# A change to a kernel

A Trainium2 kernel in raw Bass. Each change is traced through the code before it is run; then its result is given, and at the end why.

## The inputs

From the reference program:

~~~python
kernel_name = 'mk_gnn_preln_d4_gnn_r8_98f856'
~~~

The reference program's inputs, by name, type and shape:

~~~text
x: float32 [6250, 256]
src: int32 [100000]
dst: int32 [100000]
edge_type_11: int32 [100000]
L0_gnn_W_l: float32 [256, 256]
L0_gnn_W_r: float32 [256, 256]
L0_gnn_att: float32 [4, 64]
L0_gnn_bias: float32 [256]
L0_gnn_W1: float32 [256, 256]
L0_gnn_b1: float32 [256]
L0_gnn_W2: float32 [256, 256]
L0_gnn_b2: float32 [256]
L0_gnn_gamma1: float32 [256]
L0_gnn_beta1: float32 [256]
L0_gnn_gamma2: float32 [256]
L0_gnn_beta2: float32 [256]
L1_gnn_weight: float32 [256, 256]
L1_gnn_bias: float32 [256]
L1_gnn_alpha: float32 [11, 1]
L2_gnn_W1_msg: float32 [256, 256]
L2_gnn_b1_msg: float32 [256]
L2_gnn_W1_self: float32 [256, 256]
L2_gnn_b1_self: float32 [256]
L2_gnn_W2_msg: float32 [256, 256]
L2_gnn_b2_msg: float32 [256]
L2_gnn_W2_self: float32 [256, 256]
L2_gnn_b2_self: float32 [256]
L3_gnn_W_u: float32 [8, 256]
L3_gnn_b_u: float32 [8]
L3_gnn_W_v: float32 [8, 256]
~~~

## The kernel

This version passes the check below. Parts that the changes do not touch are left out, as marked.

~~~python
from contextlib import ExitStack
import numpy as np
import concourse.bass as bass
from concourse import mybir
F32 = mybir.dt.float32
I32 = mybir.dt.int32
BF16 = mybir.dt.bfloat16
ALU = mybir.AluOpType
ACT = mybir.ActivationFunctionType
AX = mybir.AxisListType
P = 128
N, D, E = (6250, 256, 100000)
NT = -(-N // P)
NP = NT * P
# ... lines 15 to 19 left out
S = 2 * NV
# ... lines 21 to 35 left out
GT = 7
# ... lines 37 to 42 left out
        self.sem, self.base = (sem, 0)
class U:
    def __init__(self, val, c):
        self.val, self.c = (val, c)
class Turn:
    def __init__(self, val, c, total, inside):
        self.val, self.c, self.total, self.inside = val, c, total, inside
    def has(self, lag):
        return self.inside or 0 <= self.c - lag < self.total
    def at(self, lag):
        return U(self.val - lag, self.c - lag)
def turns(eng, total, body, lag, steady=None, written_out=False):
# ... lines 55 to 70 left out
def build(nc, t, out):
    with ExitStack() as top:
        made = {}
        def own(name):
            made[name] = made.get(name, 0) + 1
            return name if made[name] == 1 else f'{name}_{made[name]}'
        def sb(name, shape, dt=F32, ctx=top):
            return ctx.enter_context(nc.sbuf_tensor(own(name), shape, dt))
        def bank(name, ctx):
            return ctx.enter_context(nc.psum_tensor(own(name), [P, 512], F32))
        def sem(name):
            return top.enter_context(nc.semaphore(name))
        A = sb('regionA', [P, NT * 264])
        B = sb('regionB', [P, NT * 266])
        C = sb('regionC', [P, NT * 264])
# ... lines 86 to 95 left out
        A256, B256, C256 = (tiles(A, D), tiles(B, D), tiles(C, D))
        ident = sb('ident', [P, P])
# ... lines 98 to 108 left out
        deg = sb('deg', [P, NT])
# ... lines 110 to 114 left out
        T0, T1, T2, T3 = (dram(f'table{i}', [NP, D]) for i in range(4))
# ... lines 116 to 125 left out
        x_d = dram('x_kept', [NP, D])
# ... lines 127 to 129 left out
        s_st = Count(sem('s_st'))
        s_back = Count(sem('s_back'))
        s_zero = Count(sem('s_zero'))
        s_x = [sem(f's_x{g}') for g in range(GT)]
        own_v, own_a, own_p = (sem(f's_own_{k}') for k in 'vap')
        src_full = [sem(f's_src_full{b}') for b in (0, 1)]
        src_free = [sem(f's_src_free{b}') for b in (0, 1)]
        tr_full = [sem(f's_tr_full{b}') for b in (0, 1)]
        lhs_full = [sem(f's_lhs_full{b}') for b in (0, 1)]
        mid_full = [sem(f's_mid_full{b}') for b in (0, 1)]
        act_full = [sem(f's_act_full{b}') for b in (0, 1)]
        res_full = [sem(f's_res_full{b}') for b in (0, 1)]
# ... lines 142 to 147 left out
        aux_full = [sem(f's_aux_full{b}') for b in (0, 1)]
# ... lines 149 to 153 left out
        s_units = Count(sem('s_units'))
        ring_free = [sem(f's_ring_free{b}') for b in range(RG)]
        hot_ready = [sem(f's_hot_ready{b}') for b in (0, 1)]
        s_add = Count(sem('s_add'))
# ... lines 158 to 164 left out
        def at_tile(view, v):
            return view[:, bass.ds(v, 1), :].rearrange('p a c -> p (a c)')
        def load(sp, dst, src, **kw):
            sp.dma_start(dst, src, **kw).then_inc(s_in.sem, 16)
            s_in.base += 16
        def loaded(eng):
            eng.wait_ge(s_in.sem, s_in.base)
        def phase():
            return nc.Block()
# ... lines 174 to 177 left out
        with ExitStack() as ctx:
# ... lines 179 to 201 left out
            with phase() as block:
                @block.sync
                def _(sp):
# ... lines 205 to 222 left out
                    sp.dma_start(step_d, rrow.rearrange('p c e -> p (c e)')).then_inc(s_st.sem, 16)
                    sp.dma_start(dst_d, drowe.rearrange('p c e -> p (c e)')).then_inc(s_st.sem, 16)
                    sp.dma_start(et_d, et, allow_slow_non_contiguous=True).then_inc(s_st.sem, 16)
                    sp.wait_ge(src_free[0], 1)
                    sp.sem_inc(src_free[0], -1)
                    sp.dma_start(wgt_d, wgt).then_inc(s_st.sem, 16)
                    sp.dma_start(srccol_d, srccol).then_inc(s_st.sem, 16)
                    s_st.base += 16 * (2 * SB + 5)
                    sp.wait_ge(s_st.sem, s_st.base)
                    sp.wait_ge(s_in.sem, base_in + 32)
                @block.gpsimd
                def _(g):
                    g.memset(ident[:, :], 0.0).then_inc(own_p, 1)
# ... lines 236 to 241 left out
                    g.affine_select(out=ident[:, :], in_=ident[:, :], compare_op=ALU.not_equal, fill=1.0, base=0, pattern=[[-1, P]], channel_multiplier=1).then_inc(own_p, 1)
# ... lines 243 to 253 left out
                def _(v):
                    v.memset(B256[:, NT - 1, :], 0.0).then_inc(own_v, 1)
# ... lines 256 to 313 left out
                    for c in range(SB):
                        n = min(P, ET - c * P)
                        v.wait_ge(tr_full[1], 1)
                        v.sem_inc(tr_full[1], -1)
# ... lines 318 to 362 left out
                    v.sem_inc(lhs_full[0], 1)
                    for c in range(SB):
                        n = min(P, S - c * P)
                        v.wait_ge(tr_full[0], 1)
                        v.sem_inc(tr_full[0], -1)
# ... lines 368 to 375 left out
                def _(te):
                    te.wait_ge(src_full[0], 1)
                    te.sem_inc(src_full[0], -1)
                    for c in range(SB):
# ... lines 380 to 382 left out
                        te.transpose(pss[1][:, 0:P], srowe[:, c, :], ident[:, :])
                        te.transpose(pss[1][0:1, P:2 * P], ntf[:, c:c + 1], ident[:, :])
                        te.transpose(pss[1][0:1, 2 * P:3 * P], pair[:, c:c + 1], ident[:, :]).then_inc(tr_full[1], 1)
                    te.wait_ge(res_free[1], 1)
                    te.sem_inc(res_free[1], -1)
                    te.wait_ge(lhs_full[0], 1)
                    te.sem_inc(lhs_full[0], -1)
                    for c in range(SB):
                        if c:
                            te.wait_ge(res_free[0], 1)
                            te.sem_inc(res_free[0], -1)
                        te.transpose(pss[0][:, 0:P], rrow[:, c, :], ident[:, :])
                        te.transpose(pss[0][:, P:2 * P], srow[:, c, :], ident[:, :])
                        te.transpose(pss[0][:, 2 * P:3 * P], wrow[:, c, :], ident[:, :]).then_inc(tr_full[0], 1)
# ... lines 397 to 405 stand in the diff
                        def _(sp):
                            beside(sp)
                    @block.vector
# ... lines 409 to 417 stand in the diff
                        v.sem_inc(own_v, -1)
                        v.tensor_tensor(qo, me, mo, ALU.subtract).then_inc(own_v, 1)
                        v.wait_ge(own_v, 1)
                        v.sem_inc(own_v, -1)
                        v.tensor_tensor(me, me, mo, ALU.add).then_inc(own_v, 1)
                        v.wait_ge(own_v, 1)
                        v.sem_inc(own_v, -1)
                        v.tensor_tensor(qo, qo, qo, ALU.mult).then_inc(own_v, 1)
                        v.wait_ge(own_v, 1)
                        v.sem_inc(own_v, -1)
                        v.tensor_scalar(qo, qo, 0.25, None, ALU.mult).then_inc(own_v, 1)
# ... lines 429 to 443 left out
                    def _(a):
                        a.wait_ge(ping, 1)
                        a.sem_inc(ping, -1)
                        a.activation(rstd[:, :], rstd[:, :], ACT.Sqrt, bias=eps[:, 0:1]).then_inc(pong, 1)
        def dense_loop(nsrc, ncols, wload, pre, post, mid_bias=False, nrows=0, save=None, beside=None, self_stages=(), gpsimd=None, prepare=None, first_in=None):
            with ExitStack() as ctx:
                W = sb('weights', [P, max(2 * nsrc, 4 if mid_bias else 2), ncols], F32, ctx)
                rows = sb('bias_rows', [P, nrows, D], F32, ctx) if nrows else None
                mb = sb('mid_bias', [P, 2], F32, ctx) if mid_bias else None
                hs = sb('src_tile', [P, 2, nsrc, D], F32, ctx)
                hT = sb('src_tile_T', [P, 2, 2 * nsrc, P], F32, ctx)
                uT = sb('mid_T', [P, 2, 2, P], F32, ctx) if mid_bias else None
                psT = [bank(f'psT{b}', ctx) for b in (0, 1)]
                psO = [bank(f'psO{b}', ctx) for b in (0, 1)]
                psM = [bank(f'psM{b}', ctx) for b in (0, 1)]
                with phase() as block:
                    @block.sync
                    def _(sp):
                        if first_in:
                            first_in(sp)
                        wload(sp, W, rows, mb)
                        sp.wait_ge(s_in.sem, s_in.base)
                        sp.sem_inc(src_full[0], 1)
                        sp.sem_inc(aux_full[0], 1)
                        sp.sem_inc(aux_full[1], 1)
                        if save:
                            for g in range(GT):
                                sp.wait_ge(s_add.sem, 2 + (g + 1) * GT + s_add.base)
                                for table, view in save:
                                    sp.dma_start(table[g * GT * P:(g + 1) * GT * P, :].rearrange('(t p) c -> p t c', p=P), view[:, g * GT:(g + 1) * GT, :]).then_inc(s_st.sem, 16)
                                    s_st.base += 16
                            sp.wait_ge(s_st.sem, s_st.base)
                    @block.scalar
                    def _(a):
                        a.wait_ge(aux_full[1], 1)
                        a.sem_inc(aux_full[1], -1)
                        if beside:
                            beside(a)
                        def fill(u):
# ... lines 483 to 488 left out
                            pre(a, u, hs[:, b]).then_inc(hot_full[b], 1)
                        def copyT(u):
                            b = u.c % 2
                            a.wait_ge(tr_full[b], 1)
                            a.sem_inc(tr_full[b], -1)
                            a.activation(hT[:, b].rearrange('p k n -> p (k n)'), psT[b][:, 0:2 * nsrc * P], ACT.Copy).then_inc(lhs_full[b], 1)
# ... lines 495 to 516 left out
                    def _(te):
# ... lines 518 to 521 left out
                        def trans(u):
                            b = u.c % 2
                            te.wait_ge(hot_full[b], 1)
                            te.sem_inc(hot_full[b], -1)
                            for k in range(2 * nsrc):
                                x = te.transpose(psT[b][:, k * P:(k + 1) * P], hs[:, b, k // 2, k % 2 * P:(k % 2 + 1) * P], ident[:, :])
                            x.then_inc(tr_full[b], 1)
                        def midmm(u):
                            b = u.c % 2
                            te.wait_ge(lhs_full[b], 1)
                            te.sem_inc(lhs_full[b], -1)
# ... lines 533 to 537 left out
                        def mm(u):
                            b = u.c % 2
                            if uT is None:
                                te.wait_ge(lhs_full[b], 1)
                                te.sem_inc(lhs_full[b], -1)
# ... lines 543 to 548 left out
                            te.wait_ge(s_add.sem, u.val + 1 + s_add.base)
# ... lines 550 to 570 left out
                    def _(v):
                        v.wait_ge(aux_full[0], 1)
                        v.sem_inc(aux_full[0], -1)
                        v.sem_inc(s_add.sem, 2)
                        def use(u):
# ... lines 576 to 578 left out
                            post(v, u, psO[b], rows).then_inc(s_add.sem, 1)
# ... lines 580 to 593 left out
                        elif self_stages:
                            leak_, sum_, logit_ = self_stages
                            def leak(u):
                                leak_(v, u, rows)
                            def total(u):
                                sum_(v, u, rows)
# ... lines 600 to 615 left out
                        def _(g):
                            gpsimd(g, rows)
                s_add.base += NT + 2
        def ln_pre(view, keep=None):
            def pre(a, u, hs):
                scale, bias = (rstd[:, bass.ds(u.val, 1)], nmr[:, bass.ds(u.val, 1)])
                if keep is not None:
                    a.activation(at_tile(keep, u.val), at_tile(view, u.val), ACT.Relu, bias=bias, scale=scale)
                return a.activation(hs[:, 0, :], at_tile(view, u.val), ACT.Relu, bias=bias, scale=scale)
            return pre
        def bcast_row(ap):
            return ap.rearrange('(a n) -> a n', a=1).partition_broadcast(P).rearrange('q a n -> q (a n)')
        def kchunks(w):
            return w.rearrange('(k p) n -> p k n', p=P)
        def segment_softmax(LG, logits, heads, room, peak=None, beside=None, by_step=False):
            H = 4
# ... lines 632 to 642 left out
            with ExitStack() as ctx:
                carry = sb('carry', [P, SB, 3, H], F32, ctx)
                dstrow = sb('dstrow', [P, SB, P], F32, ctx)
                ps = [bank(f'ps_s{b}', ctx) for b in (0, 1)]
                psE = [bank(f'ps_e{b}', ctx) for b in (0, 1)]
                for h0 in range(0, heads, H):
                    mine = logits[:, :, h0:h0 + H]
                    with phase() as block:
                        @block.sync
                        def _(sp):
                            if h0 == 0:
                                load(sp, dstrow[:, :, :], dst_d.rearrange('p (c e) -> p c e', e=P))
                                if by_step:
                                    load(sp, valid, step_d.rearrange('p (c e) -> p c e', e=P))
                                    load(sp, etcol, et_d, allow_slow_non_contiguous=True)
                                loaded(sp)
                                sp.sem_inc(aux_full[0], 1)
# ... lines 660 to 716 left out
                        def _(v):
# ... lines 718 to 836 left out
                            for c in range(SB):
# ... lines 838 to 840 left out
                                v.tensor_copy(carry[:, c, :, :], ps[b][:, 0:3 * H].rearrange('p (k h) -> p k h', h=H)).then_inc(own_v, 1)
# ... lines 842 to 863 left out
                            for c in range(SB):
# ... lines 865 to 867 left out
                                v.tensor_copy(mine[:, c * P:(c + 1) * P, :], ps[b][:, 0:512].rearrange('p (h s) -> p s h', s=P)).then_inc(own_v, 1)
# ... lines 869 to 888 left out
                        def _(a):
                            if beside:
                                beside(a)
                            for h in range(H):
                                a.wait_ge(ping, 1)
                                a.sem_inc(ping, -1)
                                x = a.activation(RL[:, h], RL[:, h], ACT.Exp)
                            x.then_inc(hot_full[0], 1)
# ... lines 897 to 902 left out
        def add_visits(v, u, regs, acc, ps, width, nbank):
            nt = of_visits(v, node_of, u.val * VG, regs, NT - 1)
            for j in range(VG):
                v.wait_ge(step_full, 1)
                v.sem_inc(step_full, -1)
                v.wait_ge(s_add.sem, u.val * VG + (j + nbank) + s_add.base)
                dst_ = at_tile(acc, nt[j])
                v.tensor_tensor(dst_, dst_, ps[(u.c * VG + j) % nbank][:, 0:width], ALU.add).then_inc(s_add.sem, 1)
# ... lines 911 to 915 left out
        def s_add_start(v, nbank):
            v.sem_inc(s_add.sem, nbank)
        def landed_groups(sp, s_rows, used, unused, ring, behind, by, top, keep=None, kept=None):
# ... lines 919 to 941 left out
        def gather(g, table, rows_of, s_rows, ring, per, free, idx):
            wide = 2 * per
            steps = ET // wide
            def bring(u):
                at = u.c % ring * wide
                g.tensor_copy(idx[:, at:at + wide], gidx[:, bass.ds(u.val * wide, wide)]).then_inc(own_p, 1)
# ... lines 948 to 956 left out
            for t_ in turns(g, steps, ring, 1):
# ... lines 958 to 965 left out
        def plain_pass(name, table, room, acc, acc_flat, weighted, fold=None, own=None):
            NB, HB, LATE = (12, 4, 3)
            s_rows = plain_rows
            with ExitStack() as ctx:
                G = part(room, 0, [RG * EG, D])
                idx = sb('gather_rows', [P, 2 * RG * EG], I32, ctx)
                hot = sb('hot', [P, HB, GS, P], F32, ctx)
                wgt = sb('step_weights', [P, S], F32, ctx) if weighted else None
                banks = [bank(f'ps_p{i}', ctx) for i in range(NB // 2)]
                ps = [banks[i // 2][:, i % 2 * D:(i % 2 + 1) * D] for i in range(NB)]
                if fold:
                    parts = part(fold[1], 0, [2, CHAINS + 1, D])
# ... lines 978 to 984 stand in the diff
                    psW = bank('ps_own', ctx)
                def beside(u):
                    return u.c % 2 == 0 and (not isinstance(u.val, int) or u.val // 2 < NT)
                with phase() as block:
                    @block.sync
                    def _(sp):
                        if weighted:
                            load(sp, wgt[:, :], wgt_d)
                        if fold:
                            for b in (0, 1):
# ... lines 995 to 1001 stand in the diff
                            sp.sem_inc(aux_full[1], 1)
                        landed_groups(sp, s_rows, s_units, 0, RG, RG - 2, units_by, NU)
                    @block.scalar
                    def _(a):
                        def sums_in(u):
                            b = u.c // 2 % 2
                            if beside(u):
                                a.wait_ge(src_free[b], 1)
                                a.sem_inc(src_free[b], -1)
                                a.dma_start(parts[:, b, 0:CHAINS, :], scat.rearrange('(k n) c -> n k c', k=CHAINS)[bass.ds(u.val * (P // 2), P), :, :]).then_inc(s_load[b].sem, 16)
                        def own_fill(u):
                            if beside(u):
                                a.activation(h_tile[:, :], at_tile(own[0], u.val // 2), ACT.Copy).then_inc(mid_full[0], 1)
                        def own_copyT(u):
                            if beside(u):
                                a.wait_ge(tr_full[0], 1)
                                a.sem_inc(tr_full[0], -1)
                                a.activation(hT[:, :, :].rearrange('p k n -> p (k n)'), psH[:, 0:2 * P], ACT.Copy).then_inc(lhs_full[0], 1)
                        if own:
                            for t_ in turns(a, NU, 2, 1, steady=2 * (NT - 1), written_out=True):
# ... lines 1022 to 1025 left out
                        if fold:
                            for t_ in turns(a, 2 * NT, 4, 0, written_out=True):
                                sums_in(t_.at(0))
                    @block.gpsimd
                    def _(g):
                        gather(g, table, lambda k: G[:, k, :], s_rows, RG, EG, ring_free, idx)
                    @block.tensor
                    def _(te):
                        slots, groups = registers(te, f'slot_{name}', VG), registers(te, f'group_{name}', 1)
                        def multiply(u):
# ... lines 1036 to 1040 left out
                            te.wait_ge(s_add.sem, (u.val + 1) * VG + s_add.base)
# ... lines 1042 to 1045 left out
                            x.then_inc(s_units.sem, 1)
                        def own_trans(u):
                            if beside(u):
# ... lines 1049 to 1052 left out
                                x.then_inc(tr_full[0], 1)
                        def own_mm(u):
                            if beside(u):
                                te.wait_ge(lhs_full[0], 1)
                                te.sem_inc(lhs_full[0], -1)
# ... lines 1058 to 1060 left out
                        if own:
                            te.wait_ge(aux_full[1], 1)
                            te.sem_inc(aux_full[1], -1)
                            for t_ in turns(te, NU, 4, 1, steady=2 * (NT - 1), written_out=True):
# ... lines 1065 to 1069 left out
                        else:
                            if weighted:
                                te.wait_ge(aux_full[1], 1)
                                te.sem_inc(aux_full[1], -1)
                            for t_ in turns(te, NU, 2, 0, written_out=True):
                                multiply(t_.at(0))
                    @block.vector
                    def _(v):
                        regs = registers(v, f'nt_{name}', VG)
                        if weighted or fold or own:
                            v.wait_ge(aux_full[0], 1)
                            v.sem_inc(aux_full[0], -1)
                        if fold:
                            s_add_start(v, NB)
# ... lines 1084 to 1091 left out
                                for j in range(GS):
                                    x = one_hot(v, hot[:, b, j, :], u.val * GS + j)
                            x.then_inc(hot_full[b], 1)
                        def adds(u):
                            nt = of_visits(v, node_of, u.val * VG, regs, NT - 1)
                            v.wait_ge(s_units.sem, u.val + 1 + s_units.base)
                            for j in range(VG):
                                v.wait_ge(s_add.sem, u.val * VG + (j + NB) + s_add.base)
                                x = at_tile(acc, nt[j])
                                v.tensor_tensor(x, x, ps[(u.c * VG + j) % NB], ALU.add).then_inc(s_add.sem, 1)
                        def own_out(u):
# ... lines 1103 to 1109 stand in the diff
                                v.wait_ge(s_load[b].sem, u.val // 4 * 16 + 16 + s_load[b].base)
                                v.tensor_reduce(total, parts[:, b].rearrange('p k c -> p c k'), AX.X, ALU.add).then_inc(own_v, 1)
                        def fold_add(u):
                            if beside(u):
                                v.wait_ge(own_v, 1)
                                v.sem_inc(own_v, -1)
                                v.sem_inc(src_free[u.c // 2 % 2], 1)
                                v.wait_ge(s_add.sem, max(0, u.val + 1 - LATE) * VG + NB + s_add.base)
                                x = at_tile(acc, u.val // 2)
                                v.tensor_tensor(x, x, total, ALU.add).then_inc(own_v, 1)
                                v.wait_ge(own_v, 1)
                                v.sem_inc(own_v, -1)
                        if fold:
                            for b in (0, 1):
                                v.sem_inc(src_free[b], 1)
                            for t_ in turns(v, NU, 4, LATE, steady=2 * (NT - 1), written_out=True):
# ... lines 1126 to 1136 left out
                        elif own:
                            for t_ in turns(v, NU, 4, LATE, steady=2 * (NT - 1), written_out=True):
# ... lines 1139 to 1144 left out
            s_add.base += NV + NB
            s_units.base += NU
# ... lines 1147 to 1154 left out
        def attention_fetch0(LG, attc, room):
# ... lines 1156 to 1160 left out
            with ExitStack() as ctx:
# ... lines 1162 to 1167 left out
                with phase() as block:
                    @block.sync
                    def _(sp):
                        sp.wait_ge(ping, 1)
                        sp.sem_inc(ping, -1)
                        for h in range(HEADS0):
                            load(sp, attc[h % 2 * 64:h % 2 * 64 + 64, h // 2, h:h + 1], t['L0_gnn_att'][h:h + 1, :].rearrange('a c -> c a'), allow_slow_non_contiguous=True)
                        loaded(sp)
                        sp.sem_inc(pong, 1)
                        def keep(u, b):
                            sp.dma_start(Eb[bass.ds(u.val * 2, 2), :, :].rearrange('a p c -> p a c'), G[:, b * EG:(b + 1) * EG, :].rearrange('p (a k) c -> p a (k c)', k=2)).then_inc(s_keep[b].sem, 16)
                        def kept(u, b):
                            sp.wait_ge(s_keep[b].sem, (u.val - b) // RG0 * 16 + 16 + s_keep[b].base)
                        landed_groups(sp, s_rows, s_used, 0, RG0, RG0 // 2, visits_by, NV, keep, kept)
                    @block.gpsimd
                    def _(g):
                        gather(g, T0, lambda k: G[:, k, :], s_rows, RG0, EG, ring_free, idx)
                    @block.scalar
                    def _(a):
                        def rows_in(u):
# ... lines 1188 to 1192 left out
                            a.dma_start(rows_by[:, b, :], rrow_d[bass.ds(u.val * 2, GS), :].rearrange('(a q) e -> a (q e)', a=1).partition_broadcast(P).rearrange('p a e -> p (a e)')).then_inc(s_row_in[b], 16)
                        def copyF(u):
# ... lines 1195 to 1197 left out
                            a.activation(featT[:, b].rearrange('p k n -> p (k n)'), psF[b][:, :], ACT.Copy).then_inc(act_full[b], 1)
# ... lines 1199 to 1204 left out
                    def _(te):
# ... lines 1206 to 1226 left out
                        def logit(u):
# ... lines 1228 to 1237 left out
                            if u.c % VG == VG - 1:
                                x.then_inc(aux_full[gb], 1)
# ... lines 1240 to 1251 left out
                    def _(v):
# ... lines 1253 to 1285 left out
                        def leak(u):
                            b = u.c % 2
                            v.wait_ge(own_v, 1)
                            v.sem_inc(own_v, -1)
                            v.sem_inc(s_used.sem, 1)
                            v.scalar_tensor_tensor(out=feat[:, b, :], in0=feat[:, b, :], scalar=0.2, in1=feat[:, b, :], op0=ALU.mult, op1=ALU.max).then_inc(src_full[b], 1)
# ... lines 1292 to 1320 left out
        def attention_sum(name, LG, heads, head_major, extras, count, acc, acc_flat, room):
            NB = 4
# ... lines 1323 to 1326 left out
            with ExitStack() as ctx:
                minus = sb('minus_rel', [P, S], F32, ctx)
                ps = [bank(f'ps_p{i}', ctx) for i in range(NB)]
                with phase() as block:
                    @block.sync
                    def _(sp):
                        pairs = registers(sp, f'pair_in_{name}', VG)
                        def back(u):
                            b = u.c % LB
                            pair = of_visits(sp, pair_of, u.val * VG, pairs, PAIRS - 1)
                            sp.wait_ge(back_free[b], 1)
                            sp.sem_inc(back_free[b], -1)
                            for j in range(VG):
                                sp.dma_start(GL[:, b, j, :], Eb[bass.ds(pair[j], 1), :, :].rearrange('a p c -> p (a c)')).then_inc(s_back_in[b], 16)
                        for t_ in turns(sp, NU, LB, 0):
                            back(t_.at(0))
# ... lines 1343 to 1431 left out
        def grp(view, u, n=GT):
            return view[:, bass.ds(u.val * n, n), :]
        def column_norm(Y, gamma, beta, finish, scale_, gb, beside=None):
            with ExitStack() as ctx:
# ... lines 1436 to 1440 left out
                with phase() as block:
                    @block.sync
                    def _(sp):
                        load(sp, gb[:, 0, :], bcast_row(gamma))
                        load(sp, gb[:, 1, :], bcast_row(beta))
                        if beside:
                            beside(sp)
                        sp.wait_ge(s_in.sem, s_in.base)
                        sp.sem_inc(aux_full[0], 1)
                    @block.gpsimd
                    def _(g):
                        g.memset(ones[:, 0, :], 1.0).then_inc(own_p, 1)
                        g.wait_ge(own_p, 1)
                        g.sem_inc(own_p, -1)
                        g.affine_select(out=ones[:, 1, :], in_=ones[:, 0, :], compare_op=ALU.is_ge, fill=0.0, base=TAIL - 1, pattern=[[0, P]], channel_multiplier=-1).then_inc(own_p, 1)
                        g.wait_ge(own_p, 1)
                        g.sem_inc(own_p, -1)
                        g.sem_inc(hot_full[0], 1)
                    def sums(te, rhs_of, ps, before=None):
# ... lines 1460 to 1554 left out
        def scatter_pass(SUP, room, table):
            Q = 4
            NQ = S // Q
            RB = 4
# ... lines 1559 to 1565 left out
            sums = take([RB, Q, D])
# ... lines 1567 to 1572 left out
                earlier = sb('earlier', [P, 2, Q], F32, ctx)
# ... lines 1574 to 1580 left out
                    def _(sp):
                        load(sp, source, srccol_d)
                        load(sp, wgt[:, :], wgt_d)
                        loaded(sp)
                        sp.sem_inc(aux_full[1], 1)
                        for g in range(GT):
                            sp.dma_start(table[g * GT * P:(g + 1) * GT * P, :].rearrange('(t p) c -> p t c', p=P), SUP[:, g * GT:(g + 1) * GT, :]).then_inc(s_st.sem, 16)
                            s_st.base += 16
                        def rows_in(u):
                            b = u.c % 2
                            sp.wait_ge(src_free[b], 1)
                            sp.sem_inc(src_free[b], -1)
                            sp.dma_start(srow[:, b * Q:(b + 1) * Q, :].rearrange('p q e -> p (q e)'), srcrow_d[bass.ds(u.val * Q, Q), :].rearrange('(a q) e -> a (q e)', a=1).partition_broadcast(P).rearrange('p a e -> p (a e)')).then_inc(s_load[b].sem, 16)
                        for t_ in turns(sp, NQ, 2, 0):
                            rows_in(t_.at(0))
                        sp.wait_ge(s_st.sem, s_st.base)
# ... lines 1597 to 1744 left out
        def attention_in_blocks(LG, SV, acc, acc_flat, ring_room, work_room):
            H = HEADS3
# ... lines 1747 to 1752 left out
            NB = 4
# ... lines 1754 to 1757 left out
            def take(shape):
                nonlocal at
                view = part(ring_room, at, shape)
# ... lines 1761 to 1787 left out
            with ExitStack() as ctx:
# ... lines 1789 to 1806 left out
                psT = [bank(f'psT3{b}', ctx) for b in (0, 1)]
                ps = [bank(f'ps_p{i}', ctx) for i in range(NB)]
                with phase() as block:
# ... lines 1810 to 1846 left out
                    def _(g):
                        g.memset(ones8[:, :], 1.0).then_inc(own_p, 1)
                        g.wait_ge(own_p, 1)
                        g.sem_inc(own_p, -1)
                        g.sem_inc(idx_full[0], 1)
                        gather(g, T4, lambda k: G[:, k, :], s_rows, R3, GS, free3, idx)
# ... lines 1853 to 1981 left out
                    def _(v):
# ... lines 1983 to 2117 left out
                        def settle(c):
                            v.wait_ge(weights_ready, 2 * c + 2)
                            if c:
# ... lines 2121 to 2126 left out
                                sums = at_tile(acc, node).rearrange('p (k h) -> p k h', h=H)
# ... lines 2128 to 2219 left out
        with ExitStack() as L0:
# ... lines 2221 to 2226 left out
            ACCB = tiles(B, WB)
            attention_sum('a0', LG, HEADS0, True, [(PK, HEADS0 + 1)], 1, ACCB, B[:, 0:NT * WB], A)
            with ExitStack() as ctx:
                xl = part(A, 0, [GT, D])
                sm = [sb(f'small{k}', [P, GT, HEADS0], F32, ctx) for k in range(4)]
                with phase() as block:
                    @block.sync
                    def _(sp):
                        def group(u):
                            sp.wait_ge(src_free[0], 1)
                            sp.sem_inc(src_free[0], -1)
                            sp.dma_start(xl[:, :, :], T0[bass.ds(u.val * (GT * P), GT * P), :].rearrange('(t p) c -> p t c', p=P)).then_inc(s_load[0].sem, 16)
                        for t_ in turns(sp, GT, GT, 0):
                            group(t_.at(0))
                        sp.wait_ge(s_zero.sem, s_zero.base)
                    @block.scalar
                    def _(a):
                        def exps(u):
                            a.wait_ge(src_full[0], 1)
                            a.sem_inc(src_full[0], -1)
                            a.activation(sm[0][:, :, :], sm[0][:, :, :], ACT.Exp).then_inc(own_a, 1)
                            a.wait_ge(own_a, 1)
                            a.sem_inc(own_a, -1)
                            a.activation(sm[1][:, :, :], sm[1][:, :, :], ACT.Exp).then_inc(src_full[1], 1)
                        for t_ in turns(a, GT, GT, 0):
                            exps(t_.at(0))
                    @block.vector
                    def _(v):
                        v.sem_inc(src_free[0], 1)
                        def join(u):
                            acc = ACCB[:, bass.ds(u.val * GT, GT), :]
# ... lines 2258 to 2322 left out
        def reload(sp):
            sp.dma_start(B256[:, 0:NT - 1, :], t['x'][0:(NT - 1) * P, :].rearrange('(t p) c -> p t c', p=P)).then_inc(s_back.sem, 16)
            sp.dma_start(B256[0:TAIL, NT - 1, :], t['x'][(NT - 1) * P:N, :]).then_inc(s_back.sem, 16)
# ... lines 2326 to 2338 left out
        def post_ffn(v, u, ps, rows):
            y = at_tile(C256, u.val)
            v.tensor_tensor(y, y, ps[:, 0:D], ALU.add).then_inc(own_v, 1)
# ... lines 2342 to 2350 left out
        dense_loop(1, D, w_ffn, copy_pre, post_ffn, mid_bias=True, nrows=1, prepare=(norm_mult, norm_shift))
        def add_residual(v, u, y):
            x = grp(B256, u)
# ... lines 2354 to 2358 left out
        column_norm(C256, t['L0_gnn_gamma2'], t['L0_gnn_beta2'], add_residual, scale_, gamma_beta)
        norm_ctx.close()
        ln_stats(B256)
        def w_one(name):
            def w(sp, W, rows, mb):
                load(sp, W[:, 0:2, :], kchunks(t[name]))
            return w
        def post_support(v, u, ps, rows):
            return v.tensor_copy(at_tile(A256, u.val), ps[:, 0:D])
        dense_loop(1, D, w_one('L1_gnn_weight'), ln_pre(B256), post_support)
        scatter_pass(A256, C, T1)
        plain_pass('l1', T1, C, B256, None, True, fold=(t['L1_gnn_bias'], A))
        def put_away(sp):
            for g in range(GT):
                sp.dma_start(x_d[g * GT * P:(g + 1) * GT * P, :].rearrange('(t p) c -> p t c', p=P), B256[:, g * GT:(g + 1) * GT, :]).then_inc(s_st.sem, 16)
                s_st.base += 16
        def bring_back(sp):
            for g in range(GT):
                sp.dma_start(B256[:, g * GT:(g + 1) * GT, :], x_d[g * GT * P:(g + 1) * GT * P, :].rearrange('(t p) c -> p t c', p=P)).then_inc(s_x[g], 16)
        ln_stats(B256, put_away)
        with phase() as block:
            @block.scalar
            def _(a):
                def norm(u):
                    x = a.activation(at_tile(A256, u.val), at_tile(B256, u.val), ACT.Relu, bias=nmr[:, bass.ds(u.val, 1)], scale=rstd[:, bass.ds(u.val, 1)])
                    if u.c % GT == GT - 1:
                        x.then_inc(res_full[0], 1)
                for t_ in turns(a, NT, GT, 0):
                    norm(t_.at(0))
            @block.sync
            def _(sp):
                for g in range(GT):
                    sp.wait_ge(res_full[0], 1)
                    sp.sem_inc(res_full[0], -1)
# ... lines 2393 to 2433 stand in the diff
            SV = sb('dst_scores', [P, NT, HEADS3], F32, L3)
            def w_uv(sp, W, rows, mb):
                load(sp, W[:, 0:2, 0:2 * HEADS3], kchunks(t['W_uv']))
                load(sp, rows[:, 0, 0:HEADS3], bcast_row(t['L3_gnn_b_u']))
            def pre_uv(a, u, hs):
                scale, bias = (rstd[:, bass.ds(u.val, 1)], nmr[:, bass.ds(u.val, 1)])
                a.activation(H4[:, bass.ds(u.val, 1), 0:D].rearrange('p a c -> p (a c)'), at_tile(B256, u.val), ACT.Relu, bias=bias, scale=scale)
                return a.activation(hs[:, 0, :], at_tile(B256, u.val), ACT.Relu, bias=bias, scale=scale)
            def post_uv(v, u, ps, rows):
                v.tensor_tensor(H4[:, bass.ds(u.val, 1), D:WT].rearrange('p a c -> p (a c)'), ps[:, 0:HEADS3], rows[:, 0, 0:HEADS3], ALU.add)
                return v.tensor_copy(at_tile(SV, u.val), ps[:, HEADS3:2 * HEADS3])
            dense_loop(1, 2 * HEADS3, w_uv, pre_uv, post_uv, nrows=1, save=[(T4, H4)])
            ACC3 = tiles(C, WT)
            attention_in_blocks(LG3, SV, ACC3, C[:, 0:NT * WT], B, A)
            with ExitStack() as ctx:
                rd = sb('denominators', [P, GT, HEADS3], F32, ctx)
                with phase() as block:
                    @block.vector
                    def _(v):
                        def final(u):
                            acc = ACC3[:, bass.ds(u.val * GT, GT), :]
                            v.tensor_scalar(rd[:, :, :], acc[:, :, D:WT], 0.5, None, ALU.max).then_inc(own_v, 1)
# ... lines 2456 to 2460 left out
                            rows_ = acc[:, :, 0:D].rearrange('p t (c h) -> p t c h', h=HEADS3)
# ... lines 2462 to 2464 left out
                            x = grp(B256, u)
                            v.wait_ge(s_x[u.val], 32)
                            v.tensor_tensor(x, x, acc[:, :, 0:D], ALU.add).then_inc(own_v, 1)
# ... lines 2468 to 2470 left out
                        for t_ in turns(v, GT, GT, 0):
                            final(t_.at(0))
                    @block.sync
                    def _(sp):
                        bring_back(sp)
                        for g in range(GT - 1):
                            sp.wait_ge(res_full[0], 1)
                            sp.sem_inc(res_full[0], -1)
                            sp.dma_start(out[g * GT * P:(g + 1) * GT * P, :].rearrange('(t p) c -> p t c', p=P), B256[:, g * GT:(g + 1) * GT, :]).then_inc(s_st.sem, 16)
                        sp.wait_ge(res_full[0], 1)
                        sp.sem_inc(res_full[0], -1)
                        g = GT - 1
                        sp.dma_start(out[g * GT * P:(NT - 1) * P, :].rearrange('(t p) c -> p t c', p=P), B256[:, g * GT:NT - 1, :]).then_inc(s_st.sem, 16)
                        sp.dma_start(out[(NT - 1) * P:N, :], B256[0:TAIL, NT - 1, :]).then_inc(s_st.sem, 16)
                        s_st.base += 16 * (GT + 1)
                        sp.wait_ge(s_st.sem, s_st.base)
# ... lines 2487 to 2512 left out
~~~

## The check

Each version is built for the chip and then run in the instruction-level simulator with its race detector on. The run must end, and the outputs must be finite and agree with the reference within bounds. A version can fail by a data race, a semaphore race, a deadlock, NaN or inf, wrong values, a read of memory that it has not written, or a refusal by the build. The simulator fills memory that was never written with NaN and refuses most reads of bytes that still belong to an earlier tile. The race detector takes semaphore waits and drains, with what follows from them, as order. Queue order serves between TensorE's matmuls and transposes, except in the row-tile case below; on another engine it does not order a compute instruction's write after an earlier compute instruction's read, whatever the distance. It also counts as data races, when nothing orders them, two engines on one PSUM bank and 32-partition quadrant, reads included; two matmuls from different row tiles of one tiling mode into one bank and quadrant; and two Pool instructions in which different Q7 cores both read or both write the same 16 partitions, the cores being counted from each operand's start partition. A wait on an engine's compute instruction covers its earlier compute instructions. Most reads of SBUF or PSUM bytes last written under another tensor's name are refused, padding included.

## Change 1, to the kernel above

~~~diff
--- before.py
+++ after.py
@@ -397,9 +397,9 @@
                     te.wait_ge(res_free[0], 1)
                     te.sem_inc(res_free[0], -1)
             s_in.base = base_in + 32
-        def ln_stats(view, beside=None):
+        def ln_stats(view, beside=None, parts_of=None):
             with ExitStack() as ctx:
-                st = sb('ln_parts', [P, NT, 6], F32, ctx)
+                st = parts_of if parts_of is not None else sb('ln_parts', [P, NT, 6], F32, ctx)
                 with phase() as block:
                     if beside:
                         @block.sync
@@ -409,9 +409,10 @@
                     def _(v):
                         def stats(u):
                             v.bn_stats(st[:, bass.ds(u.val, 1), :].rearrange('p a c -> p (a c)'), at_tile(view, u.val))
-                        for t_ in turns(v, NT, GT, 0):
-                            stats(t_.at(0))
-                        v.drain()
+                        if parts_of is None:
+                            for t_ in turns(v, NT, GT, 0):
+                                stats(t_.at(0))
+                            v.drain()
                         me, qe, mo, qo = (st[:, :, k] for k in (1, 2, 4, 5))
                         v.tensor_tensor(qe, qe, qo, ALU.add).then_inc(own_v, 1)
                         v.wait_ge(own_v, 1)
@@ -978,7 +979,7 @@
                     total = part(fold[1], 2 * (CHAINS + 1) * D, [D])
                 if own:
                     W = sb('own_weights', [P, 2, D], F32, ctx)
-                    ownb = sb('own_bias', [P, D], F32, ctx)
+                    ownb = sb('own_bias', [P, 2, D], F32, ctx)
                     h_tile = sb('own_tile', [P, D], F32, ctx)
                     hT = sb('own_T', [P, 2, P], F32, ctx)
                     psH = bank('ps_own_T', ctx)
@@ -995,7 +996,8 @@
                                 load(sp, parts[:, b, CHAINS, :], bcast_row(fold[0]))
                         if own:
                             load(sp, W[:, :, :], kchunks(t[own[1]]))
-                            load(sp, ownb[:, :], bcast_row(t[own[2]]))
+                            load(sp, ownb[:, 0, :], bcast_row(t[own[2]]))
+                            load(sp, ownb[:, 1, :], bcast_row(t[own[3]]))
                         if weighted or fold or own:
                             loaded(sp)
                             sp.sem_inc(aux_full[0], 1)
@@ -1103,7 +1105,11 @@
                             if beside(u):
                                 v.wait_ge(res_full[0], 1)
                                 v.sem_inc(res_full[0], -1)
-                                v.tensor_tensor(at_tile(own[0], u.val // 2), psW[:, 0:D], ownb[:, :], ALU.add)
+                                y = at_tile(own[0], u.val // 2)
+                                v.tensor_tensor(y, psW[:, 0:D], ownb[:, 0, :], ALU.add).then_inc(own_v, 1)
+                                v.wait_ge(own_v, 1)
+                                v.sem_inc(own_v, -1)
+                                v.scalar_tensor_tensor(out=y, in0=ownb[:, 1, :], scalar=deg[:, bass.ds(u.val // 2, 1)], in1=y, op0=ALU.mult, op1=ALU.add)
                         def fold_sum(u):
                             b = u.c // 2 % 2
                             if beside(u):
@@ -2393,41 +2399,113 @@
                     sp.dma_start(T2[g * GT * P:(g + 1) * GT * P, :].rearrange('(t p) c -> p t c', p=P), A256[:, g * GT:(g + 1) * GT, :]).then_inc(s_st.sem, 16)
                     s_st.base += 16
                 sp.wait_ge(s_st.sem, s_st.base)
-        plain_pass('l2a', T2, B, C256, C[:, 0:NT * D], False, own=(A256, 'L2_gnn_W1_self', 'L2_gnn_b1_self'))
-        def conv_weights(k):
-            def w(sp, W, rows, mb):
-                load(sp, W[:, 0:2, :], kchunks(t[f'L2_gnn_W{k}_msg']))
-                load(sp, rows[:, 0, :], bcast_row(t[f'L2_gnn_b{k}_msg']))
-            return w
-        def sums_pre(acc):
-            def pre(a, u, hs):
-                return a.activation(hs[:, 0, :], at_tile(acc, u.val), ACT.Copy)
-            return pre
-        def post_conv1(v, u, ps, rows):
-            y = at_tile(A256, u.val)
-            dg = deg[:, bass.ds(u.val, 1)]
-            v.tensor_tensor(y, y, ps[:, 0:D], ALU.add).then_inc(own_v, 1)
-            v.wait_ge(own_v, 1)
-            v.sem_inc(own_v, -1)
-            v.scalar_tensor_tensor(out=y, in0=rows[:, 0, :], scalar=dg, in1=y, op0=ALU.mult, op1=ALU.add).then_inc(own_v, 1)
-            v.wait_ge(own_v, 1)
-            v.sem_inc(own_v, -1)
-            return v.scalar_tensor_tensor(out=y, in0=y, scalar=0.1, in1=y, op0=ALU.mult, op1=ALU.max)
-        dense_loop(1, D, conv_weights(1), sums_pre(C256), post_conv1, nrows=1, save=[(T3, A256)])
-        plain_pass('l2b', T3, B, C256, C[:, 0:NT * D], False, own=(A256, 'L2_gnn_W2_self', 'L2_gnn_b2_self'))
-        def post_conv2(v, u, ps, rows):
-            x, y = at_tile(B256, u.val), at_tile(A256, u.val)
-            v.scalar_tensor_tensor(out=y, in0=rows[:, 0, :], scalar=deg[:, bass.ds(u.val, 1)], in1=y, op0=ALU.mult, op1=ALU.add).then_inc(own_v, 1)
-            v.wait_ge(own_v, 1)
-            v.sem_inc(own_v, -1)
-            v.tensor_tensor(y, y, ps[:, 0:D], ALU.add).then_inc(own_v, 1)
-            v.wait_ge(own_v, 1)
-            v.sem_inc(own_v, -1)
-            if u.val % GT == 0:
-                v.wait_ge(s_x[u.val // GT], 16)
-            return v.tensor_tensor(x, x, y, ALU.add)
-        dense_loop(1, D, conv_weights(2), sums_pre(C256), post_conv2, nrows=1, first_in=bring_back)
-        ln_stats(B256, put_away)
+        plain_pass('l2a', T2, B, C256, C[:, 0:NT * D], False, own=(A256, 'L2_gnn_W1_self', 'L2_gnn_b1_self', 'L2_gnn_b1_msg'))
+        def conv_dense(weights, sums, program, after):
+            DEEP = 4
+            with ExitStack() as ctx:
+                W = sb('message_weights', [P, 2, D], F32, ctx)
+                hT = sb('sums_T', [P, 3, 2, P], F32, ctx)
+                psT = [bank(f'ps_t{b}', ctx) for b in (0, 1)]
+                ps = [bank(f'ps_c{i}', ctx)[:, 0:D] for i in range(DEEP)]
+                with phase() as block:
+                    @block.sync
+                    def _(sp):
+                        load(sp, W[:, :, :], kchunks(t[weights]))
+                        loaded(sp)
+                        sp.sem_inc(aux_full[0], 1)
+                        after(sp, DEEP)
+                    @block.scalar
+                    def _(a):
+                        for i in range(NT):
+                            if i >= 3:
+                                a.wait_ge(s_units.sem, i - 2 + s_units.base)
+                            a.wait_ge(tr_full[i % 2], 1)
+                            a.sem_inc(tr_full[i % 2], -1)
+                            a.activation(hT[:, i % 3].rearrange('p k n -> p (k n)'), psT[i % 2][:, 0:2 * P], ACT.Copy).then_inc(lhs_full[i % 2], 1)
+                    @block.tensor
+                    def _(te):
+                        def trans(i):
+                            for k in (0, 1):
+                                x = te.transpose(psT[i % 2][:, k * P:(k + 1) * P], sums[:, i, k * P:(k + 1) * P], ident[:, :])
+                            x.then_inc(tr_full[i % 2], 1)
+                        def product(i):
+                            te.wait_ge(lhs_full[i % 2], 1)
+                            te.sem_inc(lhs_full[i % 2], -1)
+                            if i >= DEEP:
+                                te.wait_ge(s_add.sem, i + 1 + s_add.base)
+                            for k in (0, 1):
+                                x = te.matmul(ps[i % DEEP], hT[:, i % 3, k, :], W[:, k, :], start=k == 0, stop=k == 1)
+                            x.then_inc(s_units.sem, 1)
+                        trans(0)
+                        trans(1)
+                        te.wait_ge(aux_full[0], 1)
+                        te.sem_inc(aux_full[0], -1)
+                        for i in range(NT):
+                            product(i)
+                            if i + 2 < NT:
+                                trans(i + 2)
+                    @block.vector
+                    def _(v):
+                        s_add_start(v, DEEP)
+                        program(v, ps, DEEP)
+            s_add.base += NT + DEEP
+            s_units.base += NT
+        def conv1(v, ps, deep):
+            def total(i):
+                v.wait_ge(s_units.sem, i + 1 + s_units.base)
+                v.tensor_tensor(A256[:, i, :], A256[:, i, :], ps[i % deep], ALU.add).then_inc(own_v, 1)
+            def leak(i):
+                y = A256[:, i, :]
+                v.wait_ge(own_v, 1)
+                v.sem_inc(own_v, -1)
+                v.scalar_tensor_tensor(out=y, in0=y, scalar=0.1, in1=y, op0=ALU.mult, op1=ALU.max).then_inc(s_add.sem, 1)
+            for i in range(NT + 1):
+                if i < NT:
+                    total(i)
+                if i >= 1:
+                    leak(i - 1)
+        def save_conv1(sp, deep):
+            for g in range(GT):
+                sp.wait_ge(s_add.sem, deep + (g + 1) * GT + s_add.base)
+                sp.dma_start(T3[g * GT * P:(g + 1) * GT * P, :].rearrange('(t p) c -> p t c', p=P), A256[:, g * GT:(g + 1) * GT, :]).then_inc(s_st.sem, 16)
+                s_st.base += 16
+            sp.wait_ge(s_st.sem, s_st.base)
+        conv_dense('L2_gnn_W1_msg', C256, conv1, save_conv1)
+        plain_pass('l2b', T3, B, C256, C[:, 0:NT * D], False, own=(A256, 'L2_gnn_W2_self', 'L2_gnn_b2_self', 'L2_gnn_b2_msg'))
+        with ExitStack() as ctx:
+            st2 = sb('conv_ln_parts', [P, NT, 6], F32, ctx)
+            def conv2(v, ps, deep):
+                def total(i):
+                    v.wait_ge(s_units.sem, i + 1 + s_units.base)
+                    v.tensor_tensor(A256[:, i, :], A256[:, i, :], ps[i % deep], ALU.add).then_inc(s_add.sem, 1)
+                def residual(i):
+                    v.wait_ge(s_add.sem, deep + i + 1 + s_add.base)
+                    if i % GT == 0:
+                        v.wait_ge(s_x[i // GT], 16)
+                    v.tensor_tensor(B256[:, i, :], B256[:, i, :], A256[:, i, :], ALU.add).then_inc(own_v, 1)
+                def stats(i):
+                    v.wait_ge(own_v, 1)
+                    v.sem_inc(own_v, -1)
+                    v.bn_stats(st2[:, i, :], B256[:, i, :])
+                    if i % GT == GT - 1:
+                        v.sem_inc(res_full[0], 1)
+                for i in range(NT + 2):
+                    if i < NT:
+                        total(i)
+                    if 1 <= i <= NT:
+                        residual(i - 1)
+                    if i >= 2:
+                        stats(i - 2)
+                v.drain()
+            def rows_conv2(sp, deep):
+                bring_back(sp)
+                for g in range(GT):
+                    sp.wait_ge(res_full[0], 1)
+                    sp.sem_inc(res_full[0], -1)
+                    sp.dma_start(x_d[g * GT * P:(g + 1) * GT * P, :].rearrange('(t p) c -> p t c', p=P), B256[:, g * GT:(g + 1) * GT, :]).then_inc(s_st.sem, 16)
+                    s_st.base += 16
+            conv_dense('L2_gnn_W2_msg', C256, conv2, rows_conv2)
+            ln_stats(B256, None, st2)
         H4 = tiles(A, WT)
         with ExitStack() as L3:
             LG3 = sb('logits3', [P, ET, HEADS3], F32, L3)
~~~

### Trace

1. Hunks in order.
 - `ln_stats` gains `parts_of`. With it, `st` is the caller's tensor, and the `bn_stats` loop and its `v.drain()` are skipped.
 - `ownb` grows from `[P, D]` to `[P, 2, D]`, and a second bias row `own[3]` is loaded.
 - `own_out` becomes two VectorE instructions with an `own_v` handshake, adding `deg * ownb[:, 1, :]`.
 - The two L2 `dense_loop` calls become `conv_dense`: `W`, `hT` (3 slots), `psT` (2 banks), `ps` (4 banks), with `tr_full`, `lhs_full`, `s_units`, `s_add`, `aux_full[0]`.
 - `conv1`/`save_conv1` and `conv2`/`rows_conv2` are the programs. `st2` carries the statistics to `ln_stats(B256, None, st2)`, and `x_d` is stored from inside conv2.

2. Bias rows. Both `load` calls into `ownb` raise `s_in.base` by 16 each and precede `loaded(sp)` and the `aux_full[0]` increment, which VectorE waits on. Both rows are written under this name before `own_out` reads them. Growth is 1 KiB.

3. `own_out`. The first instruction reads one PSUM input, `psW`, and writes `y` with `.then_inc(own_v, 1)`. The wait and the -1 follow, and then the `scalar_tensor_tensor` rereads `y`. The Trainium skill warns in the VectorE page that queue order does not make a same-engine read-after-write safe; the wait supplies the order. Operands `ownb`, `deg` and `y` are SBUF from partition 0, which is legal. Could `own_v` be in use by another stage of this pass? `fold_sum` and `fold_add` are the printed users, and `own` calls have no `fold`. The pair is self-contained.

4. Is the second write to `y` ordered with later readers? It has no increment. The last owned tile is `u.val` = 96; `adds` of later units raise `s_add` on the same engine, and a wait on those covers earlier instructions. The next access to A256 is in the next block. `deg` was read by the old post functions directly after `l2a`; where it is written is left out, and no printed line of `plain_pass` writes it.

5. Transposes and `psT`. TensorE issues `trans(0)` into `psT[0]`, `trans(1)` into `psT[1]`, then `product(0)`, `trans(2)`. May `trans(2)` overwrite `psT[0]` while ScalarE reads it? `product(0)` first waits `lhs_full[0]`, incremented by activation 0 on completion, so no. Middle trip: `trans(26)` follows `product(24)`, whose wait is activation 24. Last: `i` = 46 issues `trans(48)`; 47 and 48 issue none. `tr_full[b]` and `lhs_full[b]` each hold at most one, since `trans(i+2)` is issued after activation `i`'s increment was consumed.

6. `hT` slots. Activation 3 writes slot 0, read by `product(0)`; ScalarE waits `s_units >= 1`, raised by the second matmul of `product(0)`. Activation 48 waits for 46, i.e. `product(45)`, slot 0 as well. Each slot is filled with all 256 columns before use.

7. `ps` banks. Six banks in all, each `ps` in its own, one group with `start=k == 0` per bank, so the `has_written` rule of the Trainium skill's PSUM page is kept. `product(4)` writes `ps[0]` after `s_add >= 5`. The start adds 4, so the fifth is `leak(0)` in conv1 or `total(0)` in conv2. `leak(0)` itself waited for `total(0)`, which read the bank. `product(48)` needs 49: 4 + 45, tile 44, the last user of bank 0. Products 0 to 3 need no wait.

8. Does this cycle? `leak(0)` stands after `total(1)`, needing `product(1)`, which waits only for activation 1. In general `leak(i-4)` needs `product(i-3)`, earlier than `product(i)`. Activation `i` needs `product(i-3)`, which needs activation `i-3`. No cycle. Closing counts: `s_add` gains 4 + 49 = `NT + DEEP`; `s_units` gains 49 = `NT`.

9. `own_v` in conv1. `total(0)` and `total(1)` may both have incremented before `leak(0)` waits for 1. Can the wrong increment satisfy the wait? Both come from VectorE, strict FIFO by the Trainium skill, so the wait numbered k, after k decrements, needs k+1 increments, and that includes `total(k)`. The existing `norm` phase likewise lets ScalarE run ahead on `res_full[0]` while sync waits and subtracts. 49 up, 49 down.

10. `save_conv1` waits `s_add >= 4 + 7(g+1)`; for g = 0 that is 11, so `leak(6)` is complete and tiles 0 to 6 are final. The last wait is 53. Then it waits `s_st` before the block ends, so T3 is written before the gather of `l2b`.

11. conv2. `residual(0)` waits `s_add >= 5`, met after `total(0)`; `s_x[0] >= 16` confirms the loaded B256 group. `stats(0)` consumes `own_v` for `residual(0)`. At i = 50 only `stats(48)` remains. `own_v` ends at 0.

12. `v.sem_inc(res_full[0], 1)` follows `bn_stats` without waiting for it. Is the store to `x_d` therefore early? The store reads B256; its writer `residual(i)` was waited for by `own_v` in the same `stats`. `bn_stats` merely reads B256, so it does not conflict. Seven increments (tiles 6, 13, ..., 48) meet seven waits.

13. Does the store overwrite `x_d[g]` under the `bring_back` read? `s_x[g] >= 16` was awaited by VectorE before that group's residuals, so the read had landed. The earlier `put_away` stores were covered by the `s_st` wait of the phase before `l2a`. `bring_back` writes B256 at the start of this block; the ring of `l2b` lived in B in the preceding block, and the old `first_in` call sat at the same boundary.

14. The stores' completion is not awaited in this block. Reads of B256 by `pre_uv` do not conflict. The `dense_loop` with `save` then waits `s_st.base`, which includes these 7 × 16, before region B becomes a ring and before `x_d` is reread.

15. `ln_stats` with `st2`. All 49 × 6 columns were written by `bn_stats`, and conv2 ends with `v.drain()`, which replaces the removed drain. `st2` lives until after `ln_stats`. No beside block is needed, as in `ln_stats(B256)`.

16. First access without a semaphore: `trans(0)` reads C256 last added to by VectorE in `plain_pass`. The old ScalarE read relied on the same block boundary: its `aux_full[1]` came from sync, which waited only for `s_in`. The boundary has to order all engines for it; its tail lines are left out. The removed `conv_weights` and `sums_pre` have no later printed use.

17. Values. Before, conv1 was self + bias + messages + degree × message bias, then the leak; the same sum is formed in another order. conv2 likewise adds to the residual. Growth in the new loop is 2,048 + 3,072 bytes plus 1,176 for `st2`, against 7,168 in the replaced loop.

18. Weighing. No fault found. The riskiest new access is the bank reuse by `product(i)` together with the pipelined `own_v`; `te.wait_ge(s_add.sem, i + 1 + s_add.base)` and VectorE's in-order completion close them. Some doubt remains over left-out lines. The forecast is a pass.

Verdict before the run: it passes the check (chance of passing: 84 in 100).

### Result

The version passed the check. It also gave the right result on a Trainium2 chip.

## Why change 1 passed

A near version failed with a data race:

~~~text
PsumBankConflict: PSUM bank conflict (core 0): DVE READ(ps_c0) and the earlier PE WRITE(ps_c0) both use PSUM bank 2, partitions 0-31, and nothing orders them: the earlier instruction is PE instruction #10181 and engine DVE is only synchronized with PE instructions through #10177.
Prior Instruction I-75261 :  PE Matmult out=[dt.float32@ps_c0_set+256:[[512, 128], [1, 256]]] in=[dt.float32@message_weights_set+256:[[512, 128], [1, 256]], dt.float32@sums_T_set+384:[[768, 128], [1, 128]]] start_tensor_calc=False stop_tensor_calc=True tile_size=(128, 128) tile_position=(0, 0)  update:S[s_units]++1
[cut]
~~~

From that version to this one:

~~~diff
--- before.py
+++ after.py
@@ -2402,11 +2402,10 @@
         plain_pass('l2a', T2, B, C256, C[:, 0:NT * D], False, own=(A256, 'L2_gnn_W1_self', 'L2_gnn_b1_self', 'L2_gnn_b1_msg'))
         def conv_dense(weights, sums, program, after):
-            DEEP = 8
+            DEEP = 4
             with ExitStack() as ctx:
                 W = sb('message_weights', [P, 2, D], F32, ctx)
                 hT = sb('sums_T', [P, 3, 2, P], F32, ctx)
                 psT = [bank(f'ps_t{b}', ctx) for b in (0, 1)]
-                banks = [bank(f'ps_c{i}', ctx) for i in range(DEEP // 2)]
-                ps = [banks[i // 2][:, i % 2 * D:(i % 2 + 1) * D] for i in range(DEEP)]
+                ps = [bank(f'ps_c{i}', ctx)[:, 0:D] for i in range(DEEP)]
                 with phase() as block:
                     @block.sync
~~~

The place most easily broken is the PSUM hand-over between `product(i)` on TensorE and `total(i)` on VectorE. `total(i)` waits only for `i + 1` units of `s_units`, while TensorE may already be writing the next product. That overlap is legal only if the two products lie in different banks.

`ps = [bank(f'ps_c{i}', ctx)[:, 0:D] for i in range(DEEP)]` with `DEEP = 4` gives each product its own bank. A bank is reused only after `te.wait_ge(s_add.sem, i + 1 + s_add.base)`, so `total(i - 4)` has finished reading it.

The near version put two products of 256 columns in one bank. Its message shows this: the PE write goes to `ps_c0_set+256`, the second half of `ps_c0`, and DVE reads `ps_c0`. DVE is synchronized through #10177, four PE instructions before #10181. Two transposes and two matmuls lie between the ends of successive products, so the pair is likely `total(0)` against the last matmul of `product(1)`.

The deciding rule is that two engines may not use one bank and quadrant unordered, even at disjoint columns. It is in the message, the check and the Trainium skill's PSUM page, which says the chip raises `PSUM_COLLISION`; the near version on the chip is not run.

The trace in hindsight. Step 7 decided it: "each `ps` in its own" bank, together with the `s_add` wait before reuse. It tied the separate banks to `has_written` and did not spell out that `total(i)` runs beside `product(i + 1)`; the separate banks close that too. The recounts agree: 49 tiles, `product(48)` waiting for 49 = 4 + 45, the last save wait 53, and 7,168 bytes in the replaced loop. Step 16 rested on left-out block tail lines for the unsemaphored read of C256, and step 4 on the unprinted write of `deg` and unprinted turn order. The pass settles both doubts for the simulator, and the chip run gave the right result.

To carry over. When a new loop lets VectorE read one matmul result while TensorE writes the next, check that results in flight together sit in different PSUM banks or quadrants: disjoint columns of one bank and quadrant still conflict. Check also that a wait on the reader precedes each bank's reuse.
